# A change to a kernel

A Trainium2 kernel in Tile for eight cores. Each change is traced through the code before it is run; then its result is given, and at the end why.

## The inputs

From the reference program:

~~~python
kernel_name = 'mk_rec_standalone_d1_rec_cafcfc'
_drawn_inputs = setup_float32
def setup_float32(seed: int = 0):
    np.random.seed(seed)
    _w = jnp.asarray
    def _rec_inputs():
        import jax
        import jax.numpy as jnp
        _rk = jax.random.key(0)
        r_cin_inputs = 7.22013e-05 + 1.00017 * jax.random.normal(jax.random.fold_in(_rk, 1), (1024, 32, 64), jnp.float32)
        return r_cin_inputs
    r_cin_inputs = _rec_inputs()
    def _L0_rec_setup():
        import jax, jax.numpy as jnp
        import numpy as np
        FIELD = 32
        DIM = 64
        LAYER_SIZE = (128, 128)
        def _cin(x, weights, biases):
            B, F, D = x.shape
            hidden = x
            finals = []
            n_layers = len(weights)
            for i, (w, b) in enumerate(zip(weights, biases)):
                size = w.shape[0]
                z = jnp.einsum('bhd,bfd->bhfd', hidden, x).reshape(B, hidden.shape[1] * F, D)
                y = jnp.einsum('bcd,oc->bod', z, w) + b[None, :, None]
                y = jax.nn.relu(y)
                if i != n_layers - 1:
                    hidden, direct = (y[:, :size // 2, :], y[:, size // 2:, :])
                else:
                    direct = y
                finals.append(direct)
            return jnp.concatenate(finals, axis=1).sum(-1)
        key = jax.random.key(0)
        ks = jax.random.split(key, 5)
        B = 4096
        x = jax.random.normal(ks[0], (B, FIELD, DIM), dtype=jnp.float32)
        field_nums = [FIELD]
        params = {}
        for i, size in enumerate(LAYER_SIZE):
            in_ch = field_nums[-1] * field_nums[0]
            fan = 1.0 / np.sqrt(in_ch)
            params[f'w{i}'] = jax.random.uniform(ks[1 + 2 * i % 4], (size, in_ch), minval=-fan, maxval=fan, dtype=jnp.float32)
            params[f'b{i}'] = jax.random.uniform(ks[2 + 2 * i % 4], (size,), minval=-fan, maxval=fan, dtype=jnp.float32)
            field_nums.append(size // 2)
        return {'cin_inputs': x, 'w0': params['w0'], 'b0': params['b0'], 'w1': params['w1'], 'b1': params['b1']}
    _L0_rec_all = _L0_rec_setup()
    _L0_rec_in = {k: v for k, v in _L0_rec_all.items() if k in ('w0', 'b0', 'w1', 'b1', )}
    del _L0_rec_all
    return {
        "r_cin_inputs": r_cin_inputs,
        "L0_rec_w0": _L0_rec_in["w0"],
        "L0_rec_b0": _L0_rec_in["b0"],
        "L0_rec_w1": _L0_rec_in["w1"],
        "L0_rec_b1": _L0_rec_in["b1"],
    }
def setup_float32(seed=0):
    import zlib
    import numpy as np
    out = dict(_drawn_inputs(seed))
    spreads = {}
    factors = {}
    for name, (base, spread) in spreads.items():
        noise = np.random.default_rng([zlib.crc32(name.encode()), seed]).standard_normal(out[name].shape)
        drawn = base * np.exp(spread * noise) if base else spread * noise
        out[name] = jnp.asarray(drawn.astype(out[name].dtype))
    for name, factor in factors.items():
        out[name] = (out[name] * factor).astype(out[name].dtype)
    return out
def setup_inputs():
    return {k: jnp.asarray(v).astype(jnp.bfloat16) for k, v in setup_float32(0).items()}
~~~

## The kernel

This version passes the check below.

~~~python
import concourse.bass as bass
import concourse.tile as tile
from concourse import mybir
from concourse.masks import make_identity
ACT = mybir.ActivationFunctionType
ALU = mybir.AluOpType
ENG = mybir.EngineType
BF = mybir.dt.bfloat16
F32 = mybir.dt.float32
F = 32
D = 64
BLK = 512
NR = [4, 6, 8, 16, 16, 14]
R0 = [sum(NR[:u]) for u in range(len(NR))]
SEG = [[(0, 8)], [(8, 12)], [(20, 16)], [(64, 32)], [(96, 18), (36, 14)], [(50, 14), (114, 14)]]
NE, NL = 50, 14
def input_shard_spec():
    return {"r_cin_inputs": (("core_a", "core_b", "hbm"), None, None)}
def view(t, offset, dims):
    return bass.AP(t.tensor, t.offset + offset, dims)
def pitch(t):
    return t.ap[0][0]
def pieces(u):
    return [(r, min(8, NR[u] - r)) for r in range(0, NR[u], 8)]
def kernel(tc, ins, outs):
    nc = tc.nc
    x = ins["r_cin_inputs"]
    w0, b0 = ins["L0_rec_w0"], ins["L0_rec_b0"]
    w1, b1 = ins["L0_rec_w1"], ins["L0_rec_b1"]
    out = outs[0]
    with (
        nc.allow_low_precision(reason="the sum over d stays fp32 in the engine; its one store is the bf16 output"),
        tc.sbuf_pool(name="const", bufs=1) as cst,
        tc.sbuf_pool(name="xa", bufs=2) as xa,
        tc.sbuf_pool(name="z", bufs=2) as zp,
        tc.sbuf_pool(name="h", bufs=2) as hp,
        tc.psum_pool(name="ps1", bufs=2) as ps1,
        tc.psum_pool(name="ps2", bufs=2) as ps2,
        tc.psum_pool(name="pst", bufs=2) as pst,
        tc.tile_pool(name="dram", bufs=1, space=bass.MemoryType.DRAM) as dram,
        tc.manual_schedule(engines={ENG.SP, ENG.PE, ENG.Activation, ENG.DVE, ENG.Pool}),
    ):
        scratch, loads, squares, prods, hiddens, hid, hid_s, direct = {}, {}, {}, {}, {}, {}, {}, {}
        def spread(u, engines):
            n = NR[u]
            xd = dram.tile([48, 2, n * D], BF, name="xd%d" % u)
            eng = iter(engines)
            for f0, fn in ((0, 32), (32, 16)):
                at = 0
                for r, m in SEG[u]:
                    next(eng).dma_start(
                        out=xd[f0:f0 + fn].rearrange("f h (b d) -> f (h b) d", d=D)[:, at:at + m],
                        in_=x[r:r + m, 0:fn, :].rearrange("b f d -> f b d"))
                    at += m
            scratch[u] = xd
        def load(u, engines, first=6, between=None):
            W = NR[u] * D
            xd = scratch[u][:].rearrange("f h n -> f (h n)")
            row = pitch(xd)
            A = xa.tile([128, 2, W], BF, name="A%d" % u, tag="A", bufs=3)
            B = xa.tile([128, 4, 2, W], BF, name="B%d" % u, tag="B", bufs=3)
            eng = iter(engines)
            next(eng).dma_start(out=A[:].rearrange("p h n -> p (h n)"),
                                in_=view(xd, 0, [[row, F], [0, 4], [1, 2 * W]]))
            for k in range(4):
                if k + 1 == first:
                    between()
                next(eng).dma_start(out=B[:, k].rearrange("p h n -> p (h n)"),
                                    in_=view(xd, (4 * k + 1) * row, [[row, F], [row, 4], [1, 2 * W]]))
            ps = pieces(u)
            XQ = xa.tile([128, BLK], BF, name="XQ")
            SQ = xa.tile([128, BLK], BF, name="SQ")
            q = next(eng)
            for g in range(2):
                r, n = ps[g % len(ps)]
                q.dma_start(out=XQ[64 * g:64 * g + 64, 0:n * D],
                            in_=view(xd, r * D, [[W, 2], [row, F], [1, n * D]]))
            loads[u] = A, B
            squares[u] = XQ, SQ
        def square(u):
            XQ, SQ = squares[u]
            if u == 0:
                nc.scalar.activation(SQ[0:F, 0:2 * NR[0] * D], XQ[0:F, 0:2 * NR[0] * D], ACT.Square)
            elif NR[u] % 8 == 0:
                nc.scalar.activation(SQ[:], XQ[:], ACT.Square)
            else:
                for g in range(2):
                    r, n = pieces(u)[g % len(pieces(u))]
                    p = slice(64 * g, 64 * g + 64)
                    nc.scalar.activation(SQ[p, 0:n * D], XQ[p, 0:n * D], ACT.Square)
        def spread_pe(u, A, B, XQ, j0, j1):
            n = 2 * NR[u] * D
            for j, dst in list(enumerate([A[:]] + [B[:, k] for k in range(4)]))[j0:j1]:
                ps = (ps2.tile([128, BLK], F32, name="acc") if j % 2 else
                      ps1.tile([128, BLK], F32, name="psD"))
                nc.tensor.matmul(ps[:, 0:n], lhsT=sel32[:, j, :], rhs=XQ[:, 0:n], start=True, stop=True)
                nc.scalar.activation(dst.rearrange("p h n -> p (h n)"), ps[:, 0:n], ACT.Copy)
        def replicate_pe(u, H, t):
            n = 2 * NR[u] * D
            ps = ps2.tile([128, BLK], F32, name="acc")
            nc.tensor.matmul(ps[:, 0:n], lhsT=sel64[:, (0, 2, 1, 3)[t], :],
                             rhs=hid_s[u].rearrange("p h n -> p (h n)"), start=True, stop=True)
            nc.scalar.activation(H[:, t].rearrange("p h n -> p (h n)"), ps[:, 0:n], ACT.Copy)
        def warm_pe(n):
            ps = pst.tile([128, BLK], F32, name="pt")
            for j in range(n):
                nc.tensor.matmul(ps[:].rearrange("p (a b) -> p a b", a=4), lhsT=idle[:], rhs=idle[:].unsqueeze(1).to_broadcast([128, 4, 128]), start=True, stop=True)
        def products1(u, fine=4):
            A, B = loads[u]
            prods[u] = []
            for r, n in pieces(u):
                w = n * D
                z = zp.tile([128, 4, 2, w], BF, name="z1", tag="z1", bufs=3)
                cols = slice(r * D, r * D + w)
                for k0, kn in [(k, fine) for k in range(0, 4, fine)]:
                    nc.vector.tensor_tensor(
                        out=z[:, k0:k0 + kn],
                        in0=A[:, :, cols].unsqueeze(1).to_broadcast([128, kn, 2, w]),
                        in1=B[:, k0:k0 + kn, :, cols], op=ALU.mult)
                prods[u].append(z)
        def matmuls1(u, k0=0, k1=4):
            SQ = squares[u][1]
            ps = pieces(u)
            if k0 == 0:
                hiddens[u] = [ps1.tile([128, BLK], F32, name="psH") for _ in ps]
                direct[u] = [ps1.tile([128, BLK], F32, name="psD") for _ in ps]
            psH, psD = hiddens[u], direct[u]
            for i, (r, n) in enumerate(ps):
                for k in range(k0, k1):
                    for half, pp in ((0, psH[i]), (1, psD[i])):
                        for h in range(2):
                            nc.tensor.matmul(
                                pp[64 * h:64 * h + 64, 0:n * D],
                                lhsT=w0T[:, k, 64 * half:64 * half + 64],
                                rhs=prods[u][i][:, k, h, :], start=(k == 0), stop=False,
                                tile_position=(0, 64 * h))
            if k1 < 4:
                return
            for half, pp in ((0, psH), (1, psD)):
                for i, (r, n) in enumerate(ps):
                    w = n * D
                    for h in range(2):
                        r0, c0 = (0, w * h) if u == 0 else (64 * (half if len(ps) == 1 else i) + 32 * h, 0)
                        nc.tensor.matmul(
                            pp[i][64 * h:64 * h + 64, 0:w],
                            lhsT=w0T[r0:r0 + 32, 4, 64 * half:64 * half + 64],
                            rhs=SQ[r0:r0 + 32, c0:c0 + w], start=False, stop=True,
                            tile_position=(r0, 64 * h))
        def relu1(u, i):
            w = pieces(u)[i][1] * D
            Hs = hp.tile([64, 2, w], BF, name="Hs", tag="Hs", bufs=3)
            for h in range(2):
                p = slice(64 * h, 64 * h + 64)
                nc.scalar.activation(Hs[:, h], hiddens[u][i][p, 0:w], ACT.Relu, bias=b0h[p])
            hid[u, i] = Hs
        def replicate(u, i, engines):
            w = pieces(u)[i][1] * D
            hv = hid[u, i][:].rearrange("p h n -> p (h n)")
            ph = pitch(hv)
            H = hp.tile([128, 4, 2, w], BF, name="H", tag="H", bufs=4)
            eng = iter(engines)
            windows = ((0, 0, 0, 32), (1, 32, 0, 32), (2, 16, 0, 32), (3, 48, 0, 16), (3, 0, 16, 16))
            for t, row, f0, fn in windows:
                next(eng).dma_start(
                    out=H[4 * f0:4 * (f0 + fn), t].rearrange("p h n -> p (h n)"),
                    in_=view(hv, row * ph, [[ph, fn], [0, 4], [1, 2 * w]]))
            hid[u, i] = H
        def sums(acc, rows, bias, r, col):
            junk = hp.tile([128, BLK], BF, name="junk", bufs=1)
            for j in range(rows):
                nc.scalar.activation(
                    junk[:, D * j:D * j + D], acc[:, D * j:D * j + D], ACT.Relu, bias=bias[:],
                    accum_out=r[:, col + j:col + j + 1])
        def column(u, i):
            c = R0[u] + pieces(u)[i][0]
            return (1, c - NE) if c >= NE else (0, c)
        def sums1(u, i):
            late, col = column(u, i)
            sums(direct[u][i], pieces(u)[i][1], b0d, res1[late], col)
        def products2(u, i, h, t, tn, z, t0=0):
            A, B = loads[u]
            r, n = pieces(u)[i]
            nc.vector.tensor_tensor(
                out=z[:, t0:t0 + tn],
                in0=hid[u, i][:, t:t + tn, h, :].unsqueeze(2).to_broadcast([128, tn, 4, n * D]),
                in1=B[:, :, h, r * D:(r + n) * D].unsqueeze(1).to_broadcast([128, tn, 4, n * D]), op=ALU.mult)
        def layer2(u, i, h, fine=False):
            r, n = pieces(u)[i]
            w = n * D
            acc = ps2.tile([128, BLK], F32, name="acc")
            for t in (0, 2):
                z = zp.tile([128, 2, 4, w], BF, name="z2", tag="z2", bufs=5)
                for t0, tn in ((0, 1), (1, 1)) if fine else ((0, 2),):
                    products2(u, i, h, t + t0, tn, z, t0)
                for tt in range(2):
                    for k in range(4):
                        c = 4 * (t + tt) + k
                        nc.tensor.matmul(acc[:, 0:w], lhsT=w1T[:, c, :], rhs=z[:, tt, k, :],
                                         start=(c == 0), stop=(c == 15))
            late, col = column(u, i)
            return lambda: sums(acc, n, b1t, res2[late][:, h], col)
        def layer2_last(u, i, h):
            r, n = pieces(u)[i]
            m = n // 2
            late, col = column(u, i)
            z = [zp.tile([128, 2, 4, n * D], BF, name="z2", tag="z2", bufs=5) for t in range(2)]
            for t in range(2):
                products2(u, i, h, 2 * t, 2, z[t])
            acc = [ps1.tile([128, BLK], F32, name=tag) for tag in ("psH", "psD")]
            for j in range(2):
                for c in range(16):
                    t, tt, k = c // 8, c // 4 % 2, c % 4
                    nc.tensor.matmul(acc[j][:, 0:m * D], lhsT=w1T[:, c, :],
                                     rhs=z[t][:, tt, k, m * j * D:m * (j + 1) * D],
                                     start=(c == 0), stop=(c == 15))
                if j == 0:
                    sums(acc[0], m, b1t, res2[late][:, h], col)
            y = hp.tile([128, m, D], F32, name="y", bufs=1)
            nc.vector.tensor_scalar(
                out=y[:], in0=acc[1][:, 0:m * D].rearrange("p (r d) -> p r d", d=D),
                scalar1=b1f[:], scalar2=0.0, op0=ALU.add, op1=ALU.max)
            nc.vector.tensor_reduce(out=res2[late][:, h, col + m:col + n], in_=y[:], op=ALU.add,
                                    axis=mybir.AxisListType.X)
        def transposed(r1, r2, rows, name):
            pt = pst.tile([rows, 3, 128], BF, name="pt")
            nc.tensor.transpose(pt[:, 0, :], r1[:], ident[:])
            for h in range(2):
                nc.tensor.transpose(pt[:, 1 + h, :], r2[:, h, :], ident[:])
            return pt
        def gather(pt, rows, early, name, copy):
            mine = cst.tile([rows, 2, 192], BF, name="mine" + name)
            copy(mine[:, :, 0:64], pt[:, 0, :].rearrange("p (h o) -> p h o", h=2))
            copy(mine[:, :, 64:192], pt[:, 1:3, :])
            every = cst.tile([rows, 8, 2, 192], BF, name="every" + name)
            with tc.collective(replica_groups=[list(range(8))], shared_outs=[every[:]], sems=1) as cc:
                (recv,) = cc.sems
                cc.remote_dma_broadcast_einops(
                    every[:].rearrange("p r h o -> p r (h o)"), mine[:].rearrange("p h o -> p (h o)"),
                    remote_sem=recv, repeat="R p f -> S p R f")
                cc.wait_inc(recv, 16, acquire=[every[:]])
            rows_out = out.rearrange("(r b) o -> b r o", r=8)
            if not early:
                nc.sync.dma_start(out=out.rearrange("(rh b) o -> b rh o", b=64)[NE:64],
                                  in_=every[:].rearrange("p r h o -> p (r h) o"))
                return
            n = 0
            for u in range(len(NR) - 1):
                at = 0
                for r, m in SEG[u]:
                    while m:
                        h, j = divmod(at, NR[u])
                        w = min(m, NR[u] - j)
                        (nc.sync, nc.gpsimd)[n % 2].dma_start(
                            out=rows_out[r:r + w], in_=every[R0[u] + j:R0[u] + j + w, :, h, :])
                        r, m, at, n = r + w, m - w, at + w, n + 1
        def act_copy(o, i):
            nc.scalar.activation(o, i, ACT.Copy)
        S, P, C = nc.sync, nc.gpsimd, nc.scalar
        W0 = NR[0] * D
        XQ0 = xa.tile([128, BLK], BF, name="XQ")
        w0s = cst.tile([128, 48, F], BF, name="w0s")
        S.dma_start(out=XQ0[0:F].rearrange("f (b d) -> f b d", d=D),
                    in_=x[0:2 * NR[0]].rearrange("b f d -> f b d"))
        S.dma_start(out=w0s[:, 0:F].rearrange("o h f -> o (h f)"), in_=w0[:, :])
        spread(1, (P, S))
        ident = cst.tile([128, 128], BF, name="ident")
        make_identity(nc, ident[:])
        w1s = cst.tile([128, 2 * F, F], BF, name="w1s")
        P.dma_start(out=w1s[:].rearrange("o h f -> o (h f)"), in_=w1[:, :])
        idle = cst.tile([128, 128], BF, name="idle")
        nc.vector.memset(idle[:], 1.0)
        sel32 = cst.tile([128, 5, 128], BF, name="sel32")
        nc.vector.memset(sel32[:], 0.0)
        nc.vector.memset(XQ0[32:64, :], 0.0)
        nc.vector.memset(XQ0[64:128, :], 0.0)
        warm = cst.tile([128, 1], F32, name="warm")
        nc.vector.memset(warm[:], 0.0)
        act_copy(warm[:], warm[:])
        turn32 = cst.tile([F, 2, F], BF, name="turn32")
        nc.vector.tensor_copy(turn32[:], ident[0:F, 0:F].unsqueeze(1).to_broadcast([F, 2, F]))
        turn64 = cst.tile([64, 2, 64], BF, name="turn64")
        nc.vector.tensor_copy(turn64[:], ident[0:64, 0:64].unsqueeze(1).to_broadcast([64, 2, 64]))
        nc.vector.tensor_copy(sel32[0:F, 0].rearrange("c (f q) -> c f q", q=4),
                              ident[0:F, 0:F].unsqueeze(2).to_broadcast([F, F, 4]))
        nc.vector.tensor_copy(sel32[0:F, 1:5].rearrange("c k (f q) -> c k f q", q=4),
                              view(turn32[:], 1, [[pitch(turn32[:]), F], [4, 4], [1, F], [1, 4]]))
        sel64 = cst.tile([64, 4, 128], BF, name="sel64")
        nc.vector.tensor_copy(sel64[:].rearrange("c t (f q) -> c t f q", q=4),
                              view(turn64[:], 0, [[pitch(turn64[:]), 64], [16, 4], [1, F], [0, 4]]))
        A0 = xa.tile([128, 2, W0], BF, name="A0", tag="A", bufs=3)
        B0 = xa.tile([128, 4, 2, W0], BF, name="B0", tag="B", bufs=3)
        loads[0] = A0, B0
        squares[0] = XQ0, xa.tile([128, BLK], BF, name="SQ")
        load(1, (S,) * 6)
        b0h = cst.tile([128, 1], BF, name="b0h")
        b0d = cst.tile([128, 1], BF, name="b0d")
        b1t = cst.tile([128, 1], BF, name="b1t")
        P.dma_start(out=b0h[0:64, :], in_=b0[0:64].unsqueeze(1))
        P.dma_start(out=b0h[64:128, :], in_=b0[0:64].unsqueeze(1))
        spread(2, (P,) * 2)
        P.dma_start(out=b0d[0:64, :], in_=b0[64:128].unsqueeze(1))
        P.dma_start(out=b0d[64:128, :], in_=b0[64:128].unsqueeze(1))
        P.dma_start(out=b1t[:, :], in_=b1[:].unsqueeze(1))
        warm_pe(4)
        square(0)
        spread_pe(0, A0, B0, XQ0, 0, 5)
        nc.vector.tensor_copy(w0s[:, 32:48, :], w0s[:, 0:16, :])
        w0c = cst.tile([128, 16, F], BF, name="w0c")
        nc.vector.tensor_copy(w0c[:, :, 0:16], w0s[:, 16:32, 16:32])
        nc.vector.tensor_copy(w0c[:, :, 16:32], w0s[:, 16:32, 0:16])
        w0g = zp.tile([128, 2, 4, 128], BF, name="w0g", tag="z2", bufs=5)
        p0, pc = pitch(w0s[:]), pitch(w0c[:])
        w0v = w0g[:].rearrange("o g k (f q) -> o g k f q", q=4)
        nc.vector.tensor_copy(w0v[:, 0, :, 0:16], view(w0s[:], 1, [[p0, 128], [4, 4], [33, 16], [1, 4]]))
        nc.vector.tensor_copy(w0v[:, 0, :, 16:32], view(w0c[:], 1, [[pc, 128], [4, 4], [33, 16], [1, 4]]))
        nc.vector.tensor_copy(w0v[:, 1], view(w0s[:], 32, [[p0, 128], [128, 4], [33, F], [32, 4]]))
        nc.vector.memset(w0v[:, 1, 3, :, 3], 0.0)
        w0T = cst.tile([128, 5, 128], BF, name="w0T")
        pt0 = pst.tile([128, 4, 128], F32, name="pt")
        ptq = pst.tile([128, 128], F32, name="pt")
        for k in range(4):
            for g in range(2):
                nc.tensor.matmul(pt0[:, k, :], lhsT=w0g[:, g, k, :], rhs=ident[:], start=(g == 0), stop=(g == 1))
        for q in range(4):
            nc.tensor.matmul(ptq[32 * q:32 * q + 32], lhsT=view(w0s[:], 0, [[p0, 128], [33, F]]), rhs=ident[:],
                             start=True, stop=True, tile_position=(0, 32 * q))
        act_copy(w0T[:, 0:4], pt0[:])
        act_copy(w0T[:, 4], ptq[:])
        products1(0, 1)
        b1f = cst.tile([128, 1], F32, name="b1f")
        w1e = zp.tile([128, 2 * F, 48], BF, name="w1e", tag="z2", bufs=5)
        nc.vector.tensor_copy(w1e[:, :, 0:32], w1s[:])
        nc.vector.tensor_copy(w1e[:, :, 32:48], w1s[:, :, 0:16])
        p1 = pitch(w1e[:])
        w1g = zp.tile([128, 16, 128], BF, name="w1g", tag="z2", bufs=5)
        w1T = cst.tile([128, 16, 128], BF, name="w1T")
        for t, row, f0, fn in ((0, 0, 0, 32), (1, 32, 0, 32), (2, 16, 0, 32), (3, 48, 0, 16), (3, 0, 16, 16)):
            nc.vector.tensor_copy(
                w1g[:, 4 * t:4 * t + 4].rearrange("o k (f q) -> o k f q", q=4)[:, :, f0:f0 + fn],
                view(w1e[:], 48 * row + f0 + 1, [[p1, 128], [4, 4], [49, fn], [1, 4]]))
        res1 = [cst.tile([128, NE], BF, name="res1e"), cst.tile([128, NL], BF, name="res1l")]
        res2 = [cst.tile([128, 2, NE], BF, name="res2e"), cst.tile([128, 2, NL], BF, name="res2l")]
        def block(u, i, h, *between, fine=False):
            finish = layer2(u, i, h, fine)
            for f, *args in between:
                f(*args)
            finish()
        def layer1(u, *replicas):
            matmuls1(u)
            for i, engines in enumerate(replicas):
                relu1(u, i)
                replicate(u, i, engines)
        load(2, (S,) * 6)
        spread(3, (S,) * 2)
        def prep_w1(t):
            pt = pst.tile([128, 8, 128], BF, name="pt")
            for k in range(8):
                nc.tensor.transpose(pt[:, k, :], w1g[:, 8 * t + k], ident[:])
            return lambda: act_copy(w1T[:, 8 * t:8 * t + 8, :], pt[:])
        matmuls1(0)
        relu1(0, 0)
        warm_pe(1)
        products1(1, 1)
        hid_s[0] = hid[0, 0][:]
        H0 = hp.tile([128, 4, 2, W0], BF, name="H", tag="H", bufs=4)
        hid[0, 0] = H0
        copy0 = prep_w1(0)
        replicate_pe(0, H0, 0)
        replicate_pe(0, H0, 1)
        copy0()
        copy1 = prep_w1(1)
        replicate_pe(0, H0, 2)
        replicate_pe(0, H0, 3)
        square(1)
        copy1()
        matmuls1(1)
        finish = layer2(0, 0, 0, fine=True)
        relu1(1, 0)
        replicate(1, 0, (S, P, S, P, P))
        load(3, (S,) * 6)
        sums1(0, 0)
        finish()
        block(0, 0, 1, (square, 2), (products1, 2, 1))
        layer1(2, (P,) * 5)
        sums1(1, 0)
        block(1, 0, 0)
        sums1(2, 0)
        block(1, 0, 1, (square, 3), (products1, 3, 2))
        matmuls1(3)
        relu1(3, 0)
        relu1(3, 1)
        spread(4, (S,) * 4)
        load(4, (S,) * 6, 3, lambda: replicate(3, 0, (S,) * 5))
        replicate(3, 1, (P,) * 5)
        spread(5, (S,) * 4)
        load(5, (S,) * 6)
        block(2, 0, 0)
        sums1(3, 0)
        block(2, 0, 1)
        sums1(3, 1)
        block(3, 0, 0)
        block(3, 0, 1, (square, 4), (products1, 4))
        layer1(4, (P,) * 5, (P,) * 5)
        block(3, 1, 0)
        sums1(4, 0)
        block(3, 1, 1)
        sums1(4, 1)
        block(4, 0, 0, (square, 5), (products1, 5))
        layer1(5, (P,) * 5, (P,) * 5)
        block(4, 0, 1)
        sums1(5, 0)
        block(4, 1, 0)
        sums1(5, 1)
        block(4, 1, 1)
        block(5, 0, 0)
        nc.vector.tensor_copy(b1f[:], b1t[:])
        finish = layer2(5, 0, 1)
        pt = transposed(res1[0], res2[0], NE, "e")
        gather(pt, NE, True, "e", act_copy)
        finish()
        block(5, 1, 0)
        layer2_last(5, 1, 1)
        pt = pst.tile([NL, 3, 128], BF, name="pt")
        nc.tensor.transpose(pt[:, 0, :], res1[1][:], ident[:])
        nc.tensor.transpose(pt[:, 1, :], res2[1][:, 0, :], ident[:])
        nc.tensor.transpose(pt[:, 2, :], res2[1][:, 1, :], ident[:])
        gather(pt, NL, False, "l", nc.vector.tensor_copy)
~~~

## The check

Each version is built for the chip and then run in the instruction-level simulator with its race detector on. The run must end, and the outputs must be finite and agree with the reference within bounds. A version can fail by a data race, a semaphore race, a deadlock, NaN or inf, wrong values, a read of memory that it has not written, or a refusal by the build. The simulator fills memory that was never written with NaN and refuses most reads of bytes that still belong to an earlier tile. Tile gives a tile its slot at its first write; tiles of one tag take their slots in the order in which the code first writes them, while other ready work may be reordered; a deadlock over slots is found when the kernel is built. The race detector takes semaphore waits and drains, with what follows from them, as order. Queue order serves between TensorE's matmuls and transposes, except in the row-tile case below; on another engine it does not order a compute instruction's write after an earlier compute instruction's read, whatever the distance. It also counts as data races, when nothing orders them, two engines on one PSUM bank and 32-partition quadrant, reads included; two matmuls from different row tiles of one tiling mode into one bank and quadrant; and two Pool instructions in which different Q7 cores both read or both write the same 16 partitions, the cores being counted from each operand's start partition. A wait on an engine's compute instruction covers its earlier compute instructions. Most reads of SBUF or PSUM bytes last written under another tensor's name are refused, padding included.

## Change 1, to the kernel above

~~~diff
--- before.py
+++ after.py
@@ -10,9 +10,10 @@
 F = 32
 D = 64
 BLK = 512
-NR = [4, 6, 8, 16, 16, 14]
+NR = [4, 6, 8, 8, 8, 8, 8, 14]
 R0 = [sum(NR[:u]) for u in range(len(NR))]
-SEG = [[(0, 8)], [(8, 12)], [(20, 16)], [(64, 32)], [(96, 18), (36, 14)], [(50, 14), (114, 14)]]
+SEG = [[(0, 8)], [(8, 12)], [(20, 16)], [(64, 16)], [(80, 16)], [(96, 16)], [(112, 2), (36, 14)],
+       [(50, 14), (114, 14)]]
 NE, NL = 50, 14
 def input_shard_spec():
     return {"r_cin_inputs": (("core_a", "core_b", "hbm"), None, None)}
@@ -377,49 +378,30 @@
         finish = layer2(0, 0, 0, fine=True)
         relu1(1, 0)
         replicate(1, 0, (S, P, S, P, P))
-        load(3, (S,) * 6)
         sums1(0, 0)
         finish()
+        last = len(NR) - 1
         block(0, 0, 1, (square, 2), (products1, 2, 1))
-        layer1(2, (P,) * 5)
-        sums1(1, 0)
-        block(1, 0, 0)
-        sums1(2, 0)
-        block(1, 0, 1, (square, 3), (products1, 3, 2))
-        matmuls1(3)
-        relu1(3, 0)
-        relu1(3, 1)
-        spread(4, (S,) * 4)
-        load(4, (S,) * 6, 3, lambda: replicate(3, 0, (S,) * 5))
-        replicate(3, 1, (P,) * 5)
-        spread(5, (S,) * 4)
-        load(5, (S,) * 6)
-        block(2, 0, 0)
-        sums1(3, 0)
-        block(2, 0, 1)
-        sums1(3, 1)
-        block(3, 0, 0)
-        block(3, 0, 1, (square, 4), (products1, 4))
-        layer1(4, (P,) * 5, (P,) * 5)
-        block(3, 1, 0)
-        sums1(4, 0)
-        block(3, 1, 1)
-        sums1(4, 1)
-        block(4, 0, 0, (square, 5), (products1, 5))
-        layer1(5, (P,) * 5, (P,) * 5)
-        block(4, 0, 1)
-        sums1(5, 0)
-        block(4, 1, 0)
-        sums1(5, 1)
-        block(4, 1, 1)
-        block(5, 0, 0)
+        for u in range(1, last):
+            if u + 2 <= last:
+                load(u + 2, (S,) * 6)
+            if u + 3 <= last:
+                spread(u + 3, (S,) * 4)
+            layer1(u + 1, *[(P,) * 5] * len(pieces(u + 1)))
+            if u == 1:
+                sums1(u, 0)
+            block(u, 0, 0)
+            for i in range(len(pieces(u + 1))):
+                sums1(u + 1, i)
+            block(u, 0, 1, *[(square, u + 2), (products1, u + 2, 2)] if u + 2 <= last else [])
+        block(last, 0, 0)
         nc.vector.tensor_copy(b1f[:], b1t[:])
-        finish = layer2(5, 0, 1)
+        finish = layer2(last, 0, 1)
         pt = transposed(res1[0], res2[0], NE, "e")
         gather(pt, NE, True, "e", act_copy)
         finish()
-        block(5, 1, 0)
-        layer2_last(5, 1, 1)
+        block(last, 1, 0)
+        layer2_last(last, 1, 1)
         pt = pst.tile([NL, 3, 128], BF, name="pt")
         nc.tensor.transpose(pt[:, 0, :], res1[1][:], ident[:])
         nc.tensor.transpose(pt[:, 1, :], res2[1][:, 0, :], ident[:])
~~~

### Trace

1. The diff by hunk.
 - `NR` becomes eight units `[4, 6, 8, 8, 8, 8, 8, 14]` and `SEG` gets eight lists. This touches `R0`, the xd/A/B widths, `pieces`, the result columns and the output rows of `gather`.
 - `load(3, ...)` moves out of its place after `replicate(1, ...)`; `last` is added.
 - The hand-written middle becomes `for u in range(1, last)` with load, spread, layer1, sums1 and block. It touches tags A, B (3), XQ, SQ (2), z1 (3), Hs (3), H (4), z2 (5), and PSUM tags psH, psD, acc (2 each).
 - The tail uses `last` (7) where 5 stood.

2. Index tables. The sum of `NR` is 4+6+40+14 = 64, and `R0` = 0, 4, 10, 18, 26, 34, 42, 50, so `NE` = 50 still marks the last unit and `NL` = 14. Each `SEG[u]` must total 2·NR: 8, 12, 16, 16, 16, 16, 2+14 and 14+14, all right. The samples covered are 0–8, 8–20, 20–36, 64–80, 80–96, 96–112, 112–114 with 36–50, then 50–64 with 114–128. Every one of 128 appears once.

3. Do the engine iterators in `spread` run out? One segment takes two DMAs, two take four. `spread(3, (S,) * 2)` sees one segment, so two suffice. In the loop four are offered; units 4 and 5 use two, units 6 and 7 use four. `load` takes one for A, four for B and one for `q`: six. With `first=6`, `k + 1 == first` never holds for k up to 3, so `between` stays unused.

4. Loop trips by hand.
 - u=1: load(3), spread(4), layer1(2), sums1(1), block(1,0,0), sums1(2), block(1,0,1) with square(3), products1(3).
 - u=4: load(6), spread(7), layer1(5), block(4,0,0), sums1(5), block(4,0,1) with square(6), products1(6).
 - u=5: load(7), no spread, layer1(6), sums1(6), square(7), products1(7).
 - u=6: no load, layer1(7) with two replicas, sums1(7,0) and (7,1), block(6,0,1) with nothing between.

 Each `matmuls1(u+1)` finds `prods[u+1]` and SQ from the trip before; for unit 2 these come from `block(0, 0, 1, (square, 2), (products1, 2, 1))`. Each `load(u)` follows its `spread(u)`: 3 before the loop, 4 in trip 1 for trip 2, 7 in trip 4 for trip 5.

5. Does a rotating slot wait on something later? A/B: `load(u+2)` takes the slot of unit u−1. The last reader of B is `products2` in `block(u-1, 0, 1)`, one trip earlier; for load(3) it is `block(0, 0, 1)`, now just before it. The waits therefore point backwards in the code. XQ: load(4) takes XQ2's slot, whose reader `square(2)` stands before the loop; load(7) takes XQ5's, read by square(5) in trip 3. SQ: square(4) in trip 2 takes SQ2's slot, read by `matmuls1(2)` in trip 1. No slot request runs ahead of its release.

6. PSUM tags. psD in trip 1: unit 2's tile needs unit 0's, released by `sums1(0, 0)` before the loop. Trip 2: unit 3 needs unit 1's, which `if u == 1: sums1(u, 0)` reads in trip 1. In trip 6, `layer1(7)` asks for two psH and two psD: the older owners are units 5 and 6. Their psH were read by `relu1`, their psD by sums1 in trips 4 and 5. Unit 7's own pair is read by relu1(7,0), relu1(7,1) and the sums1 calls before `layer2_last` asks again. acc alternates between two banks, and every block calls `finish()` before two more follow.

7. z1, Hs and H. z1: one tile per unit and two for unit 7; `products1(7)` in trip 5 comes after `matmuls1(6)`, so its slots are free. H: unit 4's takes H0's slot, whose readers ended in `block(0, 0, 1)`; at unit 7, the two H tiles take those of units 3 and 4, read in trips 3 and 4. Unit 0's Hs is read by the matmuls of `replicate_pe` before the loop, each later Hs by the replica DMAs of its own unit, which wait on nothing later. Deadlock over slots closes here.

8. Does an eight-row unit read unwritten bytes in `square`? `NR[u] % 8 == 0` sends units 2–6 through `nc.scalar.activation(SQ[:], XQ[:], ACT.Square)` over 128 × 512. In `load`, `pieces` gives one piece, so g = 0 and 1 both take `r, n = 0, 8`, writing partitions 0–63 and 64–127, columns 0:512. All of XQ is written under its own name. Unit 7 goes through the else branch: 512 columns on the lower half, 384 on the upper, and `matmuls1` reads w = 512 for i=0 and 384 for i=1.

9. Row tiles in `matmuls1`. For one piece, `64 * (half if len(ps) == 1 else i) + 32 * h` gives rows 0 and 32 for psH, 64 and 96 for psD. Within a bank, h=0 writes partitions 0–63 and h=1 64–127, so the two 32-row tiles keep different quadrants. The Trainium skill's PSUM page makes bank times quadrant the unit of a collision, and different quadrants run clean. For unit 7, piece i has its own psH and psD banks, and each row pair is again split by h.

10. Load windows and space. With W = 512, row pitch is 1024; the top row of k=3 is 13+31+3 = 47, inside `[48, 2, n * D]`. The largest W falls from 1024 to 896, so A and B slots shrink. Extra scratch is DRAM only. `fine=2` gives k ranges 0:2 and 2:4, covering z1 whole.

11. Output rows in `gather`. `range(len(NR) - 1)` now walks 0–6. Unit 6: segment (112, 2) gives h=0, j=0, w=2 at partition 42; (36, 14) gives at=2: w = min(14, 6) = 6 at partition 44, row 36; then at=8: h=1, j=0, w=8 at partition 42, row 42. This matches how `spread` fills `(h b)`. The late store takes samples 50–63 and 114–127 as h=0 and h=1. Columns of res1[0] and res2[0] are filled for 0..49: sums1 for units 0–6 and both h blocks for units 0–6 all precede `transposed`.

12. Do the removed blocks take an ordering with them? They held only calls that Tile's tracking orders; no hand-written wait or semaphore goes. Replicas of unit 3 move from SP to Pool queues, with the tile-tracked dependency on relu1 retained. Pool gains no compute instruction, so the Q7 rule is untouched. The collective's receive semaphore is unchanged.

13. Weighing. No fault was found. The riskiest new access is load(u+2) overwriting unit u−1's A/B slot; `block(u, 0, 1, ...)` at the end of the previous trip closes it, as its products are the last reader. Next riskiest is the two-bank request at unit 7, closed by sums1(5) and sums1(6) in earlier trips. The forecast is a pass.

Verdict before the run: it passes the check (chance of passing: 91 in 100).

### Result

The version passed the check.

## Why change 1 passed

A near version deadlocked:

~~~text
concourse.bass_interp.DeadlockException: Deadlock detected!
Tile psD_1011 (needed by I-1030, InstMatmult from kernel.py::133) is waiting for a slot of tag 'psD' (without tag= or offset=, a tile's tag is its name) of pool 'ps1' (bufs=2); all of that tag's slots are held by psD_1010, psD_901.
If the tiles on a line above must be live at the same time, raise bufs= for their tag or give some of them another tag.
Core 0, ins I-1031, InstMatmult from kernel.py::133 deadlocked waiting for instruction I-1030, InstMatmult from kernel.py::133 to start in instruction I-1031
[cut]
~~~

From that version to this one:

~~~diff
--- before.py
+++ after.py
@@ -389,9 +389,10 @@
                 spread(u + 3, (S,) * 4)
             layer1(u + 1, *[(P,) * 5] * len(pieces(u + 1)))
-            sums1(u, 0)
+            if u == 1:
+                sums1(u, 0)
             block(u, 0, 0)
+            for i in range(len(pieces(u + 1))):
+                sums1(u + 1, i)
             block(u, 0, 1, *[(square, u + 2), (products1, u + 2, 2)] if u + 2 <= last else [])
-        for i in range(2):
-            sums1(last, i)
         block(last, 0, 0)
         nc.vector.tensor_copy(b1f[:], b1t[:])
~~~

The place nearest to breaking is the loop's last trip. There `layer1(u + 1, ...)` runs `matmuls1(7)`, and unit 7 has two pieces, so it opens two `psD` tiles. Pool `ps1` gives the tag `bufs=2`, so the readers that release both banks must not stand, in their engine's fixed order, behind work that waits for that call's matmuls.

The line that keeps it right is `for i in range(len(pieces(u + 1))): sums1(u + 1, i)`. It reads a unit's `psD` in the trip that fills it, so `sums1(6, 0)` stands in trip 5, before `layer1(7)` in trip 6. `if u == 1: sums1(u, 0)` covers unit 1, which was filled before the loop.

The near version ran `sums1(u, 0)` after `layer1(u + 1, ...)`. In trip 6 unit 6's bank was therefore still unread. `psD_1010` and `psD_1011` fit unit 7's two pieces and `psD_901` is unit 6's: the message does not name the units, but unit 6's is the only earlier `psD` still unread there. The second piece's matmul waits for a slot. The release, `sums1(6, 0)`, stands on the scalar engine behind `relu1(7, ...)`, which waits for the stuck matmuls.

Two one-piece units fit in two slots, so the earlier trips held either way. The rule, slots of a tag held while their tiles are live, comes from the message and `bufs=2`. The kernel before the change kept it by issuing `sums1(4, 1)` ahead of `layer1(5, ...)`.

The trace in hindsight. The forecast was right. Step 6 decided it: it counted two `psD` requests in trip 6 against units 5 and 6, and placed their `sums1` calls in trips 4 and 5. Step 13 ranked that hazard second, behind the A/B slots.

Step 12 is false in one phrase: "Replicas of unit 3 move from SP to Pool queues". In the kernel before the change only `replicate(3, 0, (S,) * 5)` was on SP; `replicate(3, 1, (P,) * 5)` was already on Pool.

The result settles the slot questions of steps 5 to 7 for the build, and the values of steps 2, 8 and 11 for the simulator. A chip was not run.

To carry over. When a hand-written schedule becomes a uniform loop, run the trip whose unit has more pieces than the others and count the PSUM tiles of each tag still unread at that moment against `bufs`. When no other slot of the tag is free, the reader that releases a slot must not stand, in its engine's fixed order, behind work that waits for the request, as `sums1(6, 0)` stood behind `relu1(7, ...)` in the near version.
